# A change to a kernel

A Trainium2 kernel in Tile for eight cores. Each change is traced through the code before it is run; then its result is given, and at the end why.

## The inputs

From the reference program:

~~~python
kernel_name = 'mk_adj_ffn_d1_adj_r2_57984c'
~~~

The reference program's inputs, by name, type and shape, before any split over the cores:

~~~text
x: bfloat16 [4096, 128]
adj: bfloat16 [4096, 4096]
L0_gnn_kernel: bfloat16 [128, 128]
L0_gnn_bias: bfloat16 [128]
L0_gnn_beta: bfloat16 [4096]
L0_ffn_Wr: bfloat16 [128, 64]
L0_ffn_br: bfloat16 [64]
L0_ffn_W1: bfloat16 [64, 128, 256]
L0_ffn_b1: bfloat16 [64, 256]
L0_ffn_W2: bfloat16 [64, 256, 128]
L0_ffn_b2: bfloat16 [64, 128]
~~~

## The kernel

This version passes the check below.

~~~python
from concourse import mybir, bass
from concourse.libnrt import PhysicalAddress, get_dma_mask_from_physical, logical_to_physical_core_id
from concourse.masks import make_identity, make_upper_triangular
A = mybir.AluOpType
F = mybir.ActivationFunctionType
bf = mybir.dt.bfloat16
i32 = mybir.dt.int32
f32 = mybir.dt.float32
u32 = mybir.dt.uint32
C = 16
YW = 130
def input_shard_spec():
    rows = ("core_a", "core_b", "hbm")
    return {"x": (rows, None), "adj": (rows, None), "L0_gnn_beta": (rows,)}
def kernel(tc, ins, outs):
    nc = tc.nc
    out = outs[0]
    groups = [list(range(8))]
    with (
        tc.sbuf_pool(name="const", bufs=1) as cst,
        tc.sbuf_pool(name="work", bufs=1) as sb,
        tc.psum_pool(name="ps", bufs=1) as ps,
    ):
        gk = cst.tile([128, 128], bf, name="gk")
        x_lin = sb.tile([128, 4, 128], bf, name="x_lin")
        x_own = sb.tile([128, 4, 128], bf, name="x_own")
        adj = [sb.tile([128, 4096], bf, name=f"adj{t}") for t in range(2)]
        av = ins["adj"][0:256, :].rearrange("(p t) j -> p t j", t=2)
        def load_adj(q, t, h):
            q.dma_start(out=adj[t][:, h * 2048:(h + 1) * 2048], in_=av[:, t, h * 2048:(h + 1) * 2048])
        nc.scalar.dma_start(out=gk[:], in_=ins["L0_gnn_kernel"][:, :])
        nc.sync.dma_start(out=x_lin[:], in_=ins["x"].rearrange("(b p) f -> p b f", p=128))
        nc.scalar.preload_act_table_set("natural_log_exp_and_others")
        load_adj(nc.sync, 0, 0)
        nc.sync.dma_start(out=x_own[:].rearrange("p (h t) f -> p h t f", t=2), in_=ins["x"].rearrange("(h p t) f -> p h t f", h=2, t=2))
        beta_bf = cst.tile([128, 4], bf, name="beta_bf")
        nc.sync.dma_start(out=beta_bf[:].rearrange("p (h t) -> p h t", t=2), in_=ins["L0_gnn_beta"].rearrange("(h p t) -> p h t", h=2, t=2))
        wr_bf = cst.tile([128, 64], bf, name="wr_bf")
        nc.sync.dma_start(out=wr_bf[:], in_=ins["L0_ffn_Wr"][:, :])
        load_adj(nc.sync, 0, 1)
        nc.sync.dma_start(out=adj[1][:, 0:512], in_=av[:, 1, 0:512])
        gb = cst.tile([128, 128], bf, name="gb")
        def small_loads():
            nc.vector.memset(gb[0:1, 0:1], 0.0)
            nc.sync.dma_start(out=gb[:], in_=ins["L0_gnn_bias"][:].unsqueeze(0).to_broadcast([128, 128]))
            nc.sync.dma_start(out=br_bf[:], in_=ins["L0_ffn_br"][:].unsqueeze(0).to_broadcast([128, 64]))
            nc.sync.dma_start(out=b1r[:], in_=ins["L0_ffn_b1"][own8, :])
            nc.sync.dma_start(out=b2r[:], in_=ins["L0_ffn_b2"][own8, :])
        br_bf = cst.tile([128, 64], bf, name="br_bf")
        b1r = cst.tile([8, 256], bf, name="b1r")
        b2r = cst.tile([8, 128], bf, name="b2r")
        w1 = [cst.tile([128, n, 256], bf, name=f"w1{k}") for k, n in enumerate((2, 6))]
        w2 = cst.tile([128, 8, 2, 128], bf, name="w2")
        sp_pid = nc.sync.partition_id()
        own8 = bass.ds(sp_pid * 8, 8)
        act_pid = nc.scalar.partition_id()
        def load_w1():
            nc.scalar.dma_start(out=w1[0][:], in_=ins["L0_ffn_W1"][bass.ds(act_pid * 8, 2), :, :].rearrange("e d h -> d e h"))
        def load_w2():
            nc.gpsimd.memset(w1[1][0:1, 0, 0:1], 0.0)
            nc.gpsimd.memset(w2[0:1, 0, 0, 0:1], 0.0)
            nc.sync.dma_start(out=w1[1][:], in_=ins["L0_ffn_W1"][bass.ds(sp_pid * 8 + 2, 6), :, :].rearrange("e d h -> d e h"))
            nc.sync.dma_start(out=w2[:], in_=ins["L0_ffn_W2"][own8, :, :].rearrange("e (p k) f -> p e k f", k=2))
        tailb = ps.tile([128, 4, 128], f32, name="tailb")
        turn = [0]
        own_tail = []
        def tail(w=128, b=0):
            if b == 2:
                if not own_tail:
                    own_tail.append(ps.tile([128, 4, 128], f32, name="pt", bufs=3))
                t = own_tail[0]
            else:
                t = tailb
            turn[0] += 1
            return t[:, turn[0] % 4, 0:w]
        def bank():
            return ps.tile([128, 512], f32, name="acc", bufs=2)
        warm = cst.tile([128, 128], bf, name="warm")
        idb = cst.tile([128, 128], bf, name="idb")
        eps = cst.tile([128, 1], f32, name="eps")
        cen = cst.tile([128, 128], bf, name="cen")
        idf = cst.tile([128, 128], f32, name="idf")
        tri = cst.tile([128, 128], bf, name="tri")
        iota_e = cst.tile([128, 64], f32, name="iota_e")
        iota_e1 = cst.tile([1, 64], f32, name="iota_e1")
        iota_c = cst.tile([128, 8, C, 8], bf, name="iota_c")
        ysend = sb.tile([128, 4, YW], bf, name="ysend")
        yself = sb.tile([128, 4, YW], bf, name="yself")
        def spin(n):
            idle = bank()
            for i in range(n):
                nc.tensor.matmul(idle[:, 0:128], lhsT=warm[:], rhs=warm[:], start=True, stop=True)
        def constants():
            nc.vector.memset(warm[:], 0.0)
            make_identity(nc, idb[:])
            nc.vector.memset(eps[:], 1e-5)
            nc.vector.memset(one[:], 1.0)
            nc.vector.memset(ysend[:, :, 128:YW], 1.0)
            for h in range(2):
                nc.gpsimd.memset(ev[h][:], 0.0)
            nc.vector.memset(yself[:, :, 128:YW], 1.0)
            spin(16)
            nc.vector.tensor_scalar(cen[:], idb[:], -1.0 / 128, None, op0=A.add)
        def more_constants():
            nc.gpsimd.tensor_copy(idf[:], idb[:])
            make_upper_triangular(nc, tri[:])
            nc.gpsimd.iota(iota_c[:], [[0, 8], [1, C], [0, 8]], base=1, channel_multiplier=0, allow_small_or_imprecise_dtypes=True)
            nc.gpsimd.iota(iota_e1[:], [[1, 64]], base=1, channel_multiplier=0, allow_small_or_imprecise_dtypes=True)
            nc.gpsimd.iota(iota_e[:], [[1, 64]], base=0, channel_multiplier=0, allow_small_or_imprecise_dtypes=True)
        def rstd_of(out_ap, var_ap):
            nc.scalar.activation(out_ap, var_ap, F.Ln, bias=eps[:, 0:1])
            nc.scalar.activation(out_ap, out_ap, F.Exp, scale=-0.5)
        yall = sb.tile([128, 8, 4 * YW], bf, name="yall")
        mk = lambda n: [sb.tile([128, 8, 2, C, 8], bf, name=f"{n}{h}") for h in range(2)]
        rx, sx, ry, sy = mk("rx"), mk("sx"), mk("ry"), mk("sy")
        ob = [sb.tile([128, 2, 128], bf, name=f"ob{h}") for h in range(2)]
        ev = [sb.tile([128, 8, 256], bf, name=f"ev{h}") for h in range(2)]
        flat = lambda t: t[:].rearrange("p r t c e -> p r (t c e)")
        xb = sb.tile([128, 4, 128], f32, name="xb")
        mv = sb.tile([128, 12, 2], f32, name="mv")
        rs = sb.tile([128, 12], f32, name="rs")
        kh = cst.tile([128, 128], bf, name="kh")
        kl = cst.tile([128, 128], bf, name="kl")
        wrc = cst.tile([128, 64], f32, name="wrc")
        xT = sb.tile([128, 512], bf, name="xT")
        def times_k(dst, cols, scale):
            pks = [ps.tile([128, 512], f32, name=n, bufs=2)[:, 0:128] for n in ("mm", "mm", "acc", "acc")]
            for b, pk in enumerate(pks):
                nc.tensor.matmul(pk, lhsT=cols(b), rhs=kh[:], start=True, stop=False)
            for b in (0, 2, 1, 3):
                nc.tensor.matmul(pks[b], lhsT=cols(b), rhs=kl[:], start=False, stop=True)
            for b, pk in enumerate(pks):
                if b >= 2:
                    nc.scalar.activation(dst[:, b, 0:128], pk, F.Copy, scale=scale[:, b:b + 1])
                else:
                    nc.vector.tensor_scalar(dst[:, b, 0:128], pk, scale[:, b:b + 1], None, op0=A.mult)
        def four_stats(src, k):
            st = sb.tile([128, 4, 6], f32, name="st4", bufs=2)
            for b in range(4):
                nc.vector.bn_stats(st[:, b, :], src[:, b, :])
            for b in range(4):
                nc.vector.bn_aggr(mv[:, k + b, :], st[:, b, :])
        def own():
            pxT = ps.tile([128, 4, 128], bf, name="pt", bufs=3)
            pkc = tail()
            for b in range(4):
                nc.tensor.transpose(pxT[:, b, :], x_lin[:, b, :], idb[:])
            nc.tensor.matmul(pkc, lhsT=cen[:], rhs=gk[:], start=True, stop=True)
            nc.scalar.copy(xT[:], pxT[:].rearrange("p b q -> p (b q)"))
            st = sb.tile([128, 4, 6], f32, name="st4", bufs=2)
            for b in range(4):
                nc.vector.bn_stats(st[:, b, :], x_lin[:, b, :])
            nc.vector.tensor_copy(kh[:], pkc)
            for b in range(4):
                nc.vector.bn_aggr(mv[:, b, :], st[:, b, :])
            nc.vector.tensor_tensor(kl[:], pkc, kh[:], op=A.subtract)
            rstd_of(rs[:, 0:4], mv[:, 0:4, 1])
            times_k(ysend, lambda b: xT[:, b * 128:(b + 1) * 128], rs[:, 0:4])
        def own_self():
            four_stats(x_own, 8)
            rstd_of(rs[:, 8:12], mv[:, 8:12, 1])
            times_k(yself, lambda b: xT[:].rearrange("f (h p t) -> f h t p", h=2, t=2)[:, b // 2, b % 2, :], rs[:, 8:12])
        beta = cst.tile([128, 4], f32, name="beta")
        br = cst.tile([128, 64], f32, name="br")
        dbeta = cst.tile([128, 4, 128], bf, name="dbeta")
        def own_rest():
            pw = tail(64)
            nc.tensor.matmul(pw, lhsT=cen[:], rhs=wr_bf[:], start=True, stop=True)
            nc.vector.tensor_copy(beta[:], beta_bf[:])
            for b in range(4):
                nc.vector.tensor_scalar(dbeta[:, b, :], idb[:], beta[:, b:b + 1], None, op0=A.mult)
            nc.vector.tensor_copy(wrc[:], pw)
            for b in range(4):
                nc.vector.tensor_tensor(xb[:, b, :], x_own[:, b, :], gb[:], op=A.add)
            nc.vector.tensor_copy(br[:], br_bf[:])
        aT = [sb.tile([128, 32, 128], bf, name=f"aT{t}") for t in range(2)]
        aT1 = sb.tile([128, 32, 256], bf, name="aTh")
        def T(b, g, dve):
            pt = ps.tile([128, 8, 128], bf, name="pt", bufs=3)
            for k in range(8):
                n = g * 8 + k
                nc.tensor.transpose(pt[:, k, :], adj[b][:, n * 128:(n + 1) * 128], idb[:])
            if dve:
                nc.vector.tensor_copy(aT[b][:, g * 8:(g + 1) * 8, :], pt[:])
            else:
                nc.scalar.copy(aT[b][:, g * 8:(g + 1) * 8, :], pt[:])
        def transposed_load(g):
            nc.sync.dma_start_transpose(aT1[:, g * 8:(g + 1) * 8, :], ins["adj"][256:512, g * 1024:(g + 1) * 1024])
        x1 = sb.tile([128, 4, 128], f32, name="x1")
        zb = sb.tile([128, 4, 128], bf, name="zb")
        sc = sb.tile([128, 4], f32, name="sc")
        ms = sb.tile([128, 4], f32, name="ms")
        S = [sb.tile([128, 8, C, 8], bf, name=f"S{b}") for b in range(4)]
        SG = [sb.tile([128, 8, C, 8], bf, name=f"SG{b}") for b in range(4)]
        m8 = sb.tile([128, 4, 8], f32, name="m8")
        lg = sb.tile([128, 4, 64], f32, name="lg")
        oh = sb.tile([128, 4, 2, 64], bf, name="oh")
        gt = sb.tile([128, 4, 64], bf, name="gt")
        gt2 = sb.tile([128, 4, 2, 64], bf, name="gt2")
        g = sb.tile([128, 3, 4], f32, name="g")
        gg = sb.tile([128, 4, 2], f32, name="gg")
        i8 = sb.tile([128, 4, 8], u32, name="i8")
        idx = sb.tile([128, 4, 2], f32, name="idx")
        one = cst.tile([128, 1], f32, name="one")
        sel = sb.tile([128, 4, 64], bf, name="sel")
        posm = sb.tile([128, 4, 64], bf, name="posm")
        accs = {}
        def Q(b, q):
            if q == 0:
                accs[b] = bank()
            pa = accs[b][:, 0:129]
            for n in range(q * 8, q * 8 + 8):
                r, c = divmod(n, 4)
                w = aT[b][:, n, :] if b < 2 else aT1[:, n, :].rearrange("p (q t) -> p t q", t=2)[:, b - 2, :]
                nc.tensor.matmul(pa, lhsT=w, rhs=yall[:, r, c * YW:c * YW + 129], start=(n == 0), stop=False)
            if q == 3:
                nc.tensor.matmul(pa, lhsT=dbeta[:, b, :], rhs=yself[:, b, 0:129], start=False, stop=True)
        def s0a(b):
            s0r(b), s0x(b)
        def s0r(b):
            nc.vector.reciprocal(sc[:, b:b + 1], accs[b][:, 128:129])
        def s0x(b):
            pa = accs.pop(b)
            nc.vector.scalar_tensor_tensor(x1[:, b, :], pa[:, 0:128], sc[:, b:b + 1], xb[:, b, :], op0=A.mult, op1=A.add)
        sts = {}
        def s0b(b):
            sts[b] = sb.tile([128, 6], f32, name="st", bufs=4)
            nc.vector.bn_stats(sts[b][:], x1[:, b, :])
        def s0c(b):
            nc.vector.bn_aggr(mv[:, 4 + b, :], sts.pop(b)[:])
        def s0(b):
            s0a(b), s0b(b), s0c(b)
        def over_slots(ap):
            return ap.rearrange("p (r e) -> p r e", r=8).unsqueeze(2).to_broadcast([128, 8, C, 8])
        pls = {}
        def s1a(b):
            pz = tail(128, b)
            nc.tensor.transpose(pz, x1[:, b, :], idf[:])
            pls[b] = sb.tile([128, 128], f32, name="xT1", bufs=2)
            nc.scalar.copy(pls[b][:], pz)
        def s1b(b):
            k = 4 + b
            rstd_of(rs[:, k:k + 1], mv[:, k, 1:2])
        def zs(b):
            k = 4 + b
            nc.gpsimd.tensor_scalar(zb[:, b, :], x1[:, b, :], mv[:, k, 0:1], rs[:, k:k + 1], op0=A.subtract, op1=A.mult)
        def zshift(b):
            k = 4 + b
            nc.gpsimd.tensor_scalar(ms[:, b:b + 1], mv[:, k, 0:1], rs[:, k:k + 1], -1.0, op0=A.mult, op1=A.mult)
        def zs_act(b):
            k = 4 + b
            nc.scalar.activation(zb[:, b, :], x1[:, b, :], F.Identity, bias=ms[:, b:b + 1], scale=rs[:, k:k + 1])
        def s1(b):
            s1a(b), s1b(b), zs(b)
        def s2a(b):
            pl = tail(64, b)
            nc.tensor.matmul(pl, lhsT=pls.pop(b)[:], rhs=wrc[:], start=True, stop=True)
            pls[b] = pl
        def s2b(b):
            k = 4 + b
            nc.vector.scalar_tensor_tensor(lg[:, b, :], pls.pop(b), rs[:, k:k + 1], br[:], op0=A.mult, op1=A.add)
        def s2c(b):
            nc.vector.max(m8[:, b, :], lg[:, b, :])
        def s2d(b):
            nc.vector.tensor_scalar(sel[:, b, :], lg[:, b, :], m8[:, b, 1:2], None, op0=A.is_ge)
        def s2(b):
            s2a(b), s2b(b), s2c(b), s2d(b)
        def s3a(b):
            pr = tail(64, b)
            nc.tensor.matmul(pr, lhsT=tri[:], rhs=sel[:, b, :], start=True, stop=True)
            pls[b] = pr
        def s3b(b):
            nc.vector.tensor_tensor(posm[:, b, :], pls.pop(b), sel[:, b, :], op=A.mult)
        def s3c(b, rr=slice(0, 8)):
            nc.vector.tensor_tensor(S[b][:, rr], iota_c[:, rr], over_slots(posm[:, b, :])[:, rr], op=A.is_equal)
        def s3(b):
            s3a(b), s3b(b), s3c(b)
        def s4(b, on_dve=(False, False)):
            h, t = divmod(b, 2)
            for g in range(2):
                pd = bank() if b == 3 else ps.tile([128, 512], f32, name="mm", bufs=2)
                nc.tensor.matmul(pd[:], lhsT=zb[:, b, :],
                                 rhs=S[b][:, g * 4:(g + 1) * 4].rearrange("p r c e -> p (r c e)"), start=True, stop=True)
                d = sx[h][:, g * 4:(g + 1) * 4, t].rearrange("p r c e -> p r (c e)")
                if on_dve[g]:
                    nc.vector.tensor_copy(d, pd[:].rearrange("p (r f) -> p r f", r=4))
                else:
                    nc.scalar.copy(d, pd[:].rearrange("p (r f) -> p r f", r=4))
        G = [sb.tile([128, 8, 128], bf, name=f"G{b}") for b in range(4)]
        def pick(h, eng):
            bs = slice(2 * h, 2 * h + 2)
            for b in (2 * h, 2 * h + 1):
                nc.vector.max_index(i8[:, b, :], m8[:, b, :], lg[:, b, :])
            eng.tensor_copy(idx[:, bs], i8[:, bs, 0:2])
            eng.tensor_tensor(
                oh[:, bs].rearrange("p t k e -> p (t k) e"),
                iota_e[:].unsqueeze(1).to_broadcast([128, 4, 64]),
                idx[:, bs].rearrange("p t k -> p (t k)").unsqueeze(2).to_broadcast([128, 4, 64]),
                op=A.is_equal,
            )
            nc.vector.tensor_tensor(g[:, 0, bs], m8[:, bs, 1], m8[:, bs, 0], op=A.subtract)
        def gates(h):
            gate_lo(h), gate_ln(h), gate_hi(h)
        def gate_lo(h):
            bs = slice(2 * h, 2 * h + 2)
            nc.scalar.activation(g[:, 1, bs], g[:, 0, bs], F.Exp)
        def gate_ln(h):
            bs = slice(2 * h, 2 * h + 2)
            nc.scalar.activation(g[:, 2, bs], g[:, 1, bs], F.Ln, bias=one[:, 0:1])
        def gate_hi(h):
            bs = slice(2 * h, 2 * h + 2)
            nc.scalar.activation(gg[:, bs, 0], g[:, 2, bs], F.Exp, scale=-1.0)
            nc.gpsimd.tensor_tensor(gg[:, bs, 1], g[:, 1, bs], gg[:, bs, 0], op=A.mult)
            nc.gpsimd.tensor_tensor(
                gt2[:, bs].rearrange("p t k e -> p (t k) e"),
                oh[:, bs].rearrange("p t k e -> p (t k) e"),
                gg[:, bs].rearrange("p t k -> p (t k)").unsqueeze(2).to_broadcast([128, 4, 64]),
                op=A.mult,
            )
            nc.gpsimd.tensor_tensor(gt[:, bs], gt2[:, bs, 0, :], gt2[:, bs, 1, :], op=A.add)
        def gated(b, eng, rr=slice(0, 8)):
            eng.tensor_tensor(SG[b][:, rr], S[b][:, rr], over_slots(gt[:, b, :])[:, rr], op=A.mult)
        pgs = {}
        def gate_turned(b, rr=range(8)):
            if b not in pgs:
                pgs[b] = ps.tile([128, 8, 128], bf, name="tailb") if b in (0, 1, 3) else ps.tile([128, 8, 128], bf, name="pt", bufs=3)
            for r in rr:
                nc.tensor.transpose(pgs[b][:, r, :], SG[b][:, r].rearrange("p c e -> p (c e)"), idb[:])
        def gate_out(b, eng):
            pg = pgs.pop(b)
            if eng is nc.scalar:
                eng.copy(G[b][:], pg[:])
            else:
                eng.tensor_copy(G[b][:], pg[:])
        def prep_gate(b, eng):
            gate_turned(b), gate_out(b, eng)
        bT = cst.tile([128, 3, 8], f32, name="bT")
        def biases():
            pb = ps.tile([128, 3, 8], bf, name="pt", bufs=3)
            for k in range(2):
                nc.tensor.transpose(pb[:, k, :], b1r[:].rearrange("e (h k) -> e k h", k=2)[:, k, :], idb[0:8, 0:8])
            nc.tensor.transpose(pb[:, 2, :], b2r[:], idb[0:8, 0:8])
            nc.vector.tensor_copy(bT[:], pb[:])
        hTs = {}
        phs = {}
        def EA(h, e, act):
            EAm(h, e), EAe(h, e, act)
        def EAm(h, e):
            mvg = rx[h][:, :, :, :, e].rearrange("p r t c -> p (r t c)")
            ph = ps.tile([128, 2, 256], f32, name="pt", bufs=3)
            w1e = w1[e > 1][:, e - 2 * (e > 1), :].rearrange("p (m k) -> p k m", k=2)
            for k in range(2):
                nc.tensor.matmul(ph[:, k, :], lhsT=w1e[:, k, :], rhs=mvg, start=True, stop=True)
            phs[h, e] = ph
        def EAe(h, e, act):
            ph = phs.pop((h, e))
            hT = sb.tile([128, 2, 256], bf, name="hT", bufs=6)
            for k in range(2):
                if act:
                    nc.scalar.activation(hT[:, k, :], ph[:, k, :], F.Relu, bias=bT[:, k, e:e + 1])
                else:
                    nc.vector.tensor_scalar(hT[:, k, :], ph[:, k, :], bT[:, k, e:e + 1], 0.0, op0=A.add, op1=A.max)
            hTs[h, e] = hT
        def EB(h, e, act, beside=None):
            hT = hTs.pop((h, e))
            whole = bank() if e % 2 else ps.tile([128, 512], f32, name="mm", bufs=2)
            py, pf = whole[:, 0:256], whole[:, 256:257]
            for k in range(2):
                nc.tensor.matmul(py, lhsT=w2[:, e, k, :], rhs=hT[:, k, :], start=(k == 0), stop=(k == 1))
            if beside:
                beside(pf)
            d = sy[h][:, :, :, :, e].rearrange("p r t c -> p (r t c)")
            if not act:
                nc.vector.tensor_scalar(d, py, bT[:, 2, e:e + 1], None, op0=A.add)
            else:
                nc.scalar.activation(d, py, F.Identity, bias=bT[:, 2, e:e + 1])
            if beside is sum_tokens:
                nc.vector.tensor_copy(excess[:], pf)
            return pf
        ybs = {}
        def CT(b, split=True):
            h, t = divmod(b, 2)
            yb = sb.tile([128, 8, 128], bf, name="yb", bufs=2)
            parts = []
            for name, bufs, rr in (("pt", 3, range(0, 5)), ("mm", 2, range(5, 8))) if split else (("pt", 3, range(0, 8)),):
                py = ps.tile([128, len(rr), 128], bf, name=name, bufs=bufs)
                for j, r in enumerate(rr):
                    nc.tensor.transpose(py[:, j, :], ry[h][:, r, t].rearrange("p c e -> p (c e)"), idb[:])
                parts.append(py)
            ybs[b] = yb, parts
        def CE(b):
            yb, parts = ybs[b]
            if len(parts) == 1:
                nc.vector.tensor_copy(yb[:], parts[0][:])
            else:
                nc.vector.tensor_copy(yb[:, 0:5, :], parts[0][:])
                nc.scalar.copy(yb[:, 5:8, :], parts[1][:])
            ybs[b] = yb
        def set_flag(pf):
            nc.vector.tensor_scalar(flag[:], pf[0:1], 1.0, None, op0=A.min)
        pos = {}
        def CM(b):
            pos[b] = po = bank()[:, 0:128]
            yb = ybs.pop(b)
            for i, r in enumerate(range(8)):
                nc.tensor.matmul(po, lhsT=G[b][:, r, :], rhs=yb[:, r, :], start=(i == 0), stop=(i == 7))
        def CA(b):
            h, t = divmod(b, 2)
            nc.vector.tensor_tensor(ob[h][:, t, :], pos.pop(b), x1[:, b, :], op=A.add)
        cmax = sb.tile([1, 64], f32, name="cmax")
        ov = sb.tile([1, 64], f32, name="ov")
        past = sb.tile([128, 256], bf, name="past")
        excess = sb.tile([128, 1], f32, name="excess")
        flag = sb.tile([1, 1], i32, name="flag")
        cnt = sb.tile([1, 1], f32, name="cnt")
        nov = sb.tile([1, 1], i32, name="nov")
        def counts():
            pc = bank()[0:1, 0:256]
            nc.tensor.matmul(pc, lhsT=tri[:, 127:128], rhs=sel[:].rearrange("p b e -> p (b e)"), start=True, stop=True)
            return pc
        def find_overflow():
            nc.gpsimd.tensor_scalar(past[:], posm[:].rearrange("p b e -> p (b e)"), -float(C), 0.0, op0=A.add, op1=A.max)
        def sum_tokens(pf):
            for k in range(2):
                nc.tensor.matmul(pf, lhsT=past[:, k * 128:(k + 1) * 128], rhs=tri[:, 127:128], start=(k == 0), stop=(k == 1))
        def sum_all(pf):
            nc.tensor.matmul(pf[0:1], lhsT=excess[:], rhs=one[:], start=True, stop=True)
        def overflow(some):
            with tc.If(some > 0):
                nc.vector.tensor_reduce(cmax[:], counts().rearrange("p (b e) -> p e b", b=4), axis=mybir.AxisListType.X, op=A.max)
                nc.vector.scalar_tensor_tensor(ov[:], cmax[:], C + 0.5, iota_e1[:], op0=A.is_gt, op1=A.mult)
                nc.vector.tensor_scalar(cmax[:], cmax[:], C + 0.5, None, op0=A.is_gt)
                nc.vector.tensor_reduce(cnt[:], cmax[:], axis=mybir.AxisListType.X, op=A.add)
                nc.vector.tensor_copy(nov[:], cnt[:])
                n = nc.values_load(nov[:], min_val=0, max_val=64)
                gov = sb.tile([128, 4, 64], f32, name="gov")
                zT = sb.tile([128, 512], bf, name="zT")
                pz = ps.tile([128, 4, 128], bf, name="acc", bufs=2)
                for b in range(4):
                    nc.tensor.transpose(pz[:, b, :], zb[:, b, :], idb[:])
                nc.vector.tensor_copy(zT[:], pz[:].rearrange("p b q -> p (b q)"))
                nc.vector.scalar_tensor_tensor(gov[:], posm[:], C + 0.5, gt[:], op0=A.is_gt, op1=A.mult)
                with tc.For_i(0, n, 1):
                    top = sb.tile([1, 8], f32, name="top")
                    topb = sb.tile([1, 1], bf, name="topb")
                    at = sb.tile([1, 1], i32, name="at")
                    nc.vector.max(top[:], ov[:])
                    nc.vector.tensor_copy(topb[:], top[:, 0:1])
                    nc.vector.tensor_scalar(at[:], top[:, 0:1], -1.0, None, op0=A.add)
                    nc.vector.scalar_tensor_tensor(ov[:], ov[:], top[:, 0:1], ov[:], op0=A.is_lt, op1=A.mult)
                    e = nc.values_load(at[:], engines=[mybir.EngineType.SP], min_val=0, max_val=63)
                    u1 = sb.tile([128, 256], bf, name="u1")
                    u2 = sb.tile([128, 2, 128], bf, name="u2")
                    c1b = sb.tile([128, 2], bf, name="c1b")
                    c1 = sb.tile([128, 2], f32, name="c1")
                    c2 = sb.tile([128, 128], bf, name="c2")
                    nc.sync.dma_start(out=u1[:], in_=ins["L0_ffn_W1"][bass.ds(e, 1), :, :].rearrange("o d h -> d (o h)"))
                    nc.sync.dma_start(out=u2[:], in_=ins["L0_ffn_W2"][bass.ds(e, 1), :, :].rearrange("o (p k) f -> p (o k) f", k=2))
                    nc.sync.dma_start(out=c1b[:], in_=ins["L0_ffn_b1"][bass.ds(e, 1), :].rearrange("o (p k) -> p (o k)", k=2))
                    nc.sync.dma_start(out=c2[:], in_=ins["L0_ffn_b2"][bass.ds(e, 1), :].to_broadcast([128, 128]))
                    pe = bank()[:, 0:1]
                    col = sb.tile([128, 1], f32, name="col")
                    nc.tensor.matmul(pe, lhsT=tri[0:1, :], rhs=topb[:], start=True, stop=True)
                    nc.vector.tensor_scalar(col[:], pe, -1.0, None, op0=A.add)
                    one_e = sb.tile([128, 64], f32, name="one_e")
                    mine = sb.tile([128, 4, 64], f32, name="mine")
                    wt = sb.tile([128, 4], f32, name="wt")
                    nc.vector.tensor_scalar(one_e[:], iota_e[:], col[:, 0:1], None, op0=A.is_equal)
                    nc.vector.tensor_tensor(mine[:], gov[:], one_e[:].unsqueeze(1).to_broadcast([128, 4, 64]), op=A.mult)
                    nc.vector.tensor_reduce(wt[:], mine[:], axis=mybir.AxisListType.X, op=A.add)
                    nc.vector.tensor_copy(c1[:], c1b[:])
                    hO = sb.tile([128, 2, 512], bf, name="hO")
                    u1k = u1[:].rearrange("p (m k) -> p k m", k=2)
                    for k in range(2):
                        ph = bank()
                        nc.tensor.matmul(ph[:], lhsT=u1k[:, k, :], rhs=zT[:], start=True, stop=True)
                        nc.scalar.activation(hO[:, k, :], ph[:], F.Relu, bias=c1[:, k:k + 1])
                    py = ps.tile([128, 4, 128], f32, name="acc", bufs=2)
                    for b in range(4):
                        for k in range(2):
                            nc.tensor.matmul(py[:, b, :], lhsT=hO[:, k, b * 128:(b + 1) * 128], rhs=u2[:, k, :], start=(k == 0), stop=(k == 1))
                    yO = sb.tile([128, 4, 128], f32, name="yO")
                    nc.vector.tensor_tensor(yO[:], py[:], c2[:].unsqueeze(1).to_broadcast([128, 4, 128]), op=A.add)
                    for b in range(4):
                        nc.vector.scalar_tensor_tensor(x1[:, b, :], yO[:, b, :], wt[:, b:b + 1], x1[:, b, :], op0=A.mult, op1=A.add)
        E = mybir.EngineType
        D, ACT = False, True
        def gather(cc, dst, src, s):
            inc = cc.remote_dma_broadcast_einops(dst, src, remote_sem=cc.sems[s], repeat="R p f -> S p R f")
            cc.wait_inc(cc.sems[s], inc, acquire=[dst])
        def to_first(cc, dst, src, s):
            for arm in tc.SwitchCoreId([E.Pool], n=128):
                rank = arm.logical % 8
                chip = arm.logical - rank
                phys = [logical_to_physical_core_id(chip + r, arm.node_id_4) for r in range(8)]
                masks = [get_dma_mask_from_physical(p, phys[0]) for p in phys]
                pa = PhysicalAddress.from_phys(phys[0], node_id=arm.node_id_4)
                cc.remote_dma(dst[:, rank, :], src, remote_sem=cc.sems[s], pid=pa.pnc, routing_id=pa.rid, dma_engine_mask=masks[rank])
                if rank == 0:
                    cc.wait_inc(cc.sems[s], sum(m.bit_count() for m in masks), acquire=[dst])
        def a2a(cc, dst, src, s):
            inc = cc.remote_dma_broadcast_einops(flat(dst), flat(src), remote_sem=cc.sems[s], rearrange="R p S f -> S p R f")
            cc.wait_inc(cc.sems[s], inc, acquire=[flat(dst)])
        with tc.manual_schedule(engines={E.PE, E.DVE, E.Activation, E.Pool, E.SP}):
            with tc.collective(replica_groups=groups, shared_outs=[yall[:]], sems=1) as ca:
                constants()
                own()
                small_loads()
                gather(ca, yall[:], ysend[:].rearrange("p b f -> p (b f)"), 0)
            T(0, 0, True)
            own_self()
            nc.scalar.dma_start(out=adj[1][:, 512:2048], in_=av[:, 1, 512:2048])
            T(0, 1, False)
            T(0, 2, True), T(0, 3, False)
            load_w1()
            more_constants()
            own_rest()
            nc.sync.dma_start_transpose(aT[1][:, 16:32, :], av[:, 1, 2048:4096])
            for g4 in range(4):
                transposed_load(g4)
            spin(10)
            for q in range(4):
                Q(0, q)
            s0(0)
            T(1, 0, True)
            s1(0)
            T(1, 1, False)
            Q(1, 0)
            s2(0)
            Q(1, 2), Q(1, 1), Q(1, 3)
            s3a(0)
            Q(2, 0)
            s3b(0)
            s0(1)
            s1(1)
            s3c(0)
            Q(3, 0)
            s2a(1)
            s4(0, (False, False))
            s2b(1), s2c(1), s2d(1)
            Q(2, 1)
            s3(1)
            biases()
            Q(3, 1), Q(2, 2)
            pick(0, nc.vector)
            s4(1, (False, True))
            Q(3, 2)
            with tc.collective(
                replica_groups=groups,
                shared_outs=[flat(rx[0]), flat(rx[1]), flat(ry[0]), flat(ry[1]), ev[0][:], ev[1][:]],
                sems=6,
            ) as cc:
                a2a(cc, rx[0], sx[0], 0)
                load_w2()
                gates(0)
                lo, hi = slice(0, 4), slice(4, 8)
                Q(2, 3)
                s0a(2)
                Q(3, 3)
                s0r(3), s0b(2), s0x(3), s0c(2), s0b(3)
                s1a(2), s1b(2)
                s0c(3)
                gated(0, nc.gpsimd, lo)
                zs(2)
                s2a(2)
                s1a(3), s1b(3)
                zshift(3)
                gated(0, nc.gpsimd, hi)
                EA(0, 0, ACT)
                s2a(3)
                s2b(2), s2c(2), s2d(2), s2b(3)
                EAm(0, 1)
                s3a(2)
                s2c(3), s3b(2), s2d(3), s3c(2, lo)
                EAe(0, 1, ACT)
                zs_act(3)
                s3a(3)
                EA(0, 2, ACT)
                s3c(2, hi), s3b(3), s3c(3, lo), s3c(3, hi)
                s4(2, (False, True))
                EAm(0, 3)
                s4(3, (False, True))
                EAm(0, 4)
                gate_turned(0)
                gated(1, nc.gpsimd)
                a2a(cc, rx[1], sx[1], 1)
                for n in range(2, 14):
                    if n > 4:
                        EAm(n // 8, n % 8)
                    if n > 2:
                        EAe(n // 8, n % 8, n % 2 == 0)
                    if n == 3:
                        gate_out(0, nc.vector)
                    if n == 8:
                        gate_hi(1)
                        gated(2, nc.gpsimd)
                    if n == 13:
                        set_flag(pf)
                    if 2 < n < 13:
                        pf = EB((n - 3) // 8, (n - 3) % 8, n not in (3, 9, 11), {9: sum_tokens, 12: sum_all}.get(n))
                    if n == 3:
                        pick(1, nc.vector)
                        find_overflow()
                    if n == 6:
                        gate_lo(1)
                    if n == 7:
                        gate_ln(1)
                        gate_turned(1)
                    if n == 10:
                        a2a(cc, ry[0], sy[0], 2)
                        gated(3, nc.gpsimd)
                EA(1, 6, ACT)
                EB(1, 2, ACT)
                EA(1, 7, D)
                EB(1, 3, ACT)
                EB(1, 4, D)
                EB(1, 5, ACT)
                gate_turned(2, range(0, 4))
                EB(1, 6, D)
                EB(1, 7, ACT)
                a2a(cc, ry[1], sy[1], 3)
                CT(0, False)
                CT(1)
                overflow(nc.values_load(flag[:], min_val=0, max_val=1))
                CE(0)
                gate_out(1, nc.scalar)
                CE(1)
                gate_turned(2, range(4, 8))
                CM(0)
                gate_out(2, nc.scalar)
                prep_gate(3, nc.vector)
                CM(1)
                CA(0), CA(1)
                ovw = out.rearrange("(r h p t) f -> h p r (t f)", r=8, h=2, t=2)
                to_first(cc, ev[0][:], ob[0][:].rearrange("p b f -> p (b f)"), 4)
                with tc.If(sp_pid == 0):
                    nc.sync.dma_start(out=ovw[0], in_=ev[0][:])
                CT(2), CE(2)
                CT(3), CE(3)
                CM(2), CM(3)
                CA(2), CA(3)
                to_first(cc, ev[1][:], ob[1][:].rearrange("p b f -> p (b f)"), 5)
                with tc.If(sp_pid == 0):
                    nc.sync.dma_start(out=ovw[1], in_=ev[1][:])
~~~

## The check

Each version is built for the chip and then run in the instruction-level simulator with its race detector on. The run must end, and the outputs must be finite and agree with the reference within bounds. A version can fail by a data race, a semaphore race, a deadlock, NaN or inf, wrong values, a read of memory that it has not written, or a refusal by the build. The simulator fills memory that was never written with NaN and refuses most reads of bytes that still belong to an earlier tile. Tile gives a tile its slot at its first write; tiles of one tag take their slots in the order in which the code first writes them, while other ready work may be reordered; a deadlock over slots is found when the kernel is built. The race detector takes semaphore waits and drains, with what follows from them, as order. Queue order serves between TensorE's matmuls and transposes, except in the row-tile case below; on another engine it does not order a compute instruction's write after an earlier compute instruction's read, whatever the distance. It also counts as data races, when nothing orders them, two engines on one PSUM bank and 32-partition quadrant, reads included; two matmuls from different row tiles of one tiling mode into one bank and quadrant; and two Pool instructions in which different Q7 cores both read or both write the same 16 partitions, the cores being counted from each operand's start partition. A wait on an engine's compute instruction covers its earlier compute instructions. Most reads of SBUF or PSUM bytes last written under another tensor's name are refused, padding included.

## Change 1, to the kernel above

~~~diff
--- before.py
+++ after.py
@@ -287,18 +287,24 @@
                 else:
                     nc.scalar.copy(d, pd[:].rearrange("p (r f) -> p r f", r=4))
         G = [sb.tile([128, 8, 128], bf, name=f"G{b}") for b in range(4)]
-        def pick(h, eng):
+        def pick(h):
+            pick_idx(h), pick_f32(h), pick_hot(h)
+        def pick_idx(h):
             bs = slice(2 * h, 2 * h + 2)
             for b in (2 * h, 2 * h + 1):
                 nc.vector.max_index(i8[:, b, :], m8[:, b, :], lg[:, b, :])
-            eng.tensor_copy(idx[:, bs], i8[:, bs, 0:2])
-            eng.tensor_tensor(
+            nc.vector.tensor_tensor(g[:, 0, bs], m8[:, bs, 1], m8[:, bs, 0], op=A.subtract)
+        def pick_f32(h):
+            bs = slice(2 * h, 2 * h + 2)
+            nc.vector.tensor_copy(idx[:, bs], i8[:, bs, 0:2])
+        def pick_hot(h):
+            bs = slice(2 * h, 2 * h + 2)
+            nc.vector.tensor_tensor(
                 oh[:, bs].rearrange("p t k e -> p (t k) e"),
                 iota_e[:].unsqueeze(1).to_broadcast([128, 4, 64]),
                 idx[:, bs].rearrange("p t k -> p (t k)").unsqueeze(2).to_broadcast([128, 4, 64]),
                 op=A.is_equal,
             )
-            nc.vector.tensor_tensor(g[:, 0, bs], m8[:, bs, 1], m8[:, bs, 0], op=A.subtract)
         def gates(h):
             gate_lo(h), gate_ln(h), gate_hi(h)
         def gate_lo(h):
@@ -542,7 +548,7 @@
             s3(1)
             biases()
             Q(3, 1), Q(2, 2)
-            pick(0, nc.vector)
+            pick(0)
             s4(1, (False, True))
             Q(3, 2)
             with tc.collective(
@@ -591,21 +597,26 @@
                         EAe(n // 8, n % 8, n % 2 == 0)
                     if n == 3:
                         gate_out(0, nc.vector)
-                    if n == 8:
-                        gate_hi(1)
-                        gated(2, nc.gpsimd)
+                    if n == 5:
+                        pick_f32(1)
+                    if n == 6:
+                        pick_hot(1)
                     if n == 13:
                         set_flag(pf)
                     if 2 < n < 13:
                         pf = EB((n - 3) // 8, (n - 3) % 8, n not in (3, 9, 11), {9: sum_tokens, 12: sum_all}.get(n))
                     if n == 3:
-                        pick(1, nc.vector)
+                        pick_idx(1)
                         find_overflow()
+                    if n == 4:
+                        gate_lo(1)
+                    if n == 5:
+                        gate_ln(1)
                     if n == 6:
-                        gate_lo(1)
+                        gate_hi(1)
                     if n == 7:
-                        gate_ln(1)
                         gate_turned(1)
+                        gated(2, nc.gpsimd)
                     if n == 10:
                         a2a(cc, ry[0], sy[0], 2)
                         gated(3, nc.gpsimd)
~~~

### Trace

1. The diff, hunk by hunk.
 - Hunk 1 splits `pick(h, eng)` into `pick_idx`, `pick_f32` and `pick_hot`, all on VectorE, with `pick(h)` as a wrapper. Buffers: `i8`, `m8`, `lg`, `idx`, `oh`, `iota_e`, `g`. The subtract into `g[:, 0, bs]` moves ahead of the `idx` copy.
 - Hunk 2 makes `pick(0, nc.vector)` into `pick(0)`.
 - Hunk 3, in `for n in range(2, 14)`: `pick(1, ...)` at n=3 becomes `pick_idx(1)`, with `pick_f32(1)` at n=5 and `pick_hot(1)` at n=6. `gate_lo(1)` moves 6→4, `gate_ln(1)` 7→5, `gate_hi(1)` 8→6, and `gated(2, nc.gpsimd)` 8→7. Buffers: `g`, `gg`, `oh`, `gt2`, `gt`, `S[2]`, `SG[2]`. No pool tag, PSUM tile, shape or explicit semaphore is altered.

2. Names in hunk 1. `pick_idx` uses `bs`, `i8`, `m8`, `lg`, `g`. Does `g` mean the tile? `g = sb.tile([128, 3, 4], f32, name="g")` stands in the enclosing scope. The local `g` of `s4` and the parameter of `T` belong to those functions, and `for g4` at the top uses another name. `pick_f32` and `pick_hot` each define their own `bs`. `eng` no longer appears in any body, and both former callers of `pick` are in the diff. No missing name.

3. `pick(0)`. The order is now max_index b=0, max_index b=1, `g[:, 0, 0:2]` subtract, `idx[:, 0:2]` copy, `oh[:, 0:2]` compare. The subtract reads only `m8[:, 0:2, 0..1]`, written by `s2c(0)` and `s2c(1)` earlier. `s2(0)` and `s2b(1), s2c(1), s2d(1)` both precede. The copy still follows the max_index writes it reads, and the compare follows the copy. `gates(0)` comes afterwards and reads `g[:, 0, 0:2]` and `oh[:, 0:2]`. Every producer precedes its consumer.

4. The loop for h=1, traced by hand with the order of tests in the body: EAm, EAe, gate_out, pick_f32, pick_hot, set_flag, EB, pick_idx, gate_lo, gate_ln, gate_hi, gate_turned, then n=10.
 - n=2: nothing runs, since EAm needs n>4, EAe n>2.
 - n=3: `EAe(0,3)` on VectorE, `gate_out(0)`, `EB(0,0)` on VectorE, then `pick_idx(1)` writes `i8[:, 2]`, `i8[:, 3]`, `g[:, 0, 2:4]`. `find_overflow` is on Pool.
 - n=4: `EAe(0,4)` and `EB(0,1)` on ScalarE, then `gate_lo(1)` reads `g[:, 0, 2:4]`, writes `g[:, 1, 2:4]`.
 - n=5: `EAm(0,5)`, `EAe(0,5)`, `pick_f32(1)` writes `idx[:, 2:4]` from `i8[:, 2:4, 0:2]`, `EB(0,2)`, `gate_ln(1)` writes `g[:, 2, 2:4]`.
 - n=6: `pick_hot(1)` writes `oh[:, 2:4]`, `EB(0,3)`, then `gate_hi(1)`: ScalarE writes `gg[:, 2:4, 0]`, Pool writes `gg[:, 2:4, 1]`, `gt2[:, 2:4]`, `gt[:, 2:4]`.
 - n=7: `gate_turned(1)` on TensorE, `gated(2)` on Pool reads `S[2]` and `gt[:, 2]`.
 - n=10: `a2a(cc, ry[0], ...)`, `gated(3)` reads `gt[:, 3]`.
 - n=13: `EAe(1,5)` and `set_flag(pf)`, as before.

5. Could `gate_hi(1)` at n=6 read `oh` before it is written? In that trip the `if n == 6: pick_hot(1)` block stands above EB, and the `gate_hi(1)` block below it. The write is recorded first, so a VectorE-to-Pool wait follows from the dependency. Had `gate_hi(1)` stayed above `pick_hot(1)`, Pool would have read unwritten `oh`; it does not.

6. Same-engine chains. VectorE writes `i8`, then `idx`, then `oh`; ScalarE writes `g[:, 1]`, `g[:, 2]`, `gg`. The Trainium skill warns on its VectorE page that the pipeline flush does not make a read-after-write on the same engine safe without a semaphore. None of these instructions is inside `tile_critical`, and `tc.manual_schedule` with its engine set is the setting of the whole kernel; Tile derives the waits from tile accesses, for same-engine pairs too. `pick_f32` and `pick_hot` are ordinary tile accesses, so they get them. Splitting a chain only adds distance between links.

7. Write after read. Do the moved writes reach bytes still read for h=0? `bs` is 2:4 for h=1, 0:2 for h=0. `gated(1, nc.gpsimd)` before the loop reads `gt[:, 1]`, while `gate_hi(1)` writes `gt[:, 2:4]`. `gg`, `gt2`, `oh`, `idx` are disjoint likewise. `g[:, k, bs]` is disjoint in its last dimension. `SG[2]` and `SG[3]` are single tiles per block, written once; `SG[2]` is first read by `gate_turned(2, range(0, 4))` after the loop. No new overlap.

8. Pool order. Before: `find_overflow`, three operations of `gate_hi(1)`, `gated(2)`, the n=10 exchange, `gated(3)`. After: the same sequence, since Pool's items at n=8 moved to n=6 and n=7 and nothing of Pool stood between. Neighbouring Pool instructions read and write operands starting at partition 0, so each Q7 core meets only its own 16 partitions. The GPSIMD hazard between cores does not arise.

9. ScalarE order. The three activations now precede some EAe and EB work. Can a cycle form? `gate_lo(1)` waits on VectorE's n=3 subtract, which stands behind `EAe(0,3)`, `gate_out(0)`, and the n=3 `EB` on VectorE; these wait on TensorE transposes and matmuls recorded earlier. `gate_hi(1)`'s ScalarE part needs only `g[:, 2]`. Each wait points to an earlier recorded instruction, so these waits cannot close a loop.

10. Slots. `hT` (6), `pt` (3), `acc` and `mm` (2 each) are first written by EAm, EAe and EB, whose order is untouched. `tailb` has one slot: `pgs[0]` is read out by `gate_out(0)` at n=3, then `pgs[1]` is written at n=7, as before. `gate_turned(1)` reads `SG[1]`, made by `gated(1, nc.gpsimd)` ahead of the loop. `gated(2)` in the same trip writes `SG[2]`, another tile. No slot wait is new.

11. PSUM and operand legality. The moved operations touch SBUF alone, so no bank pairing is added on purpose. Timing shifts elsewhere could bring two engines together on one bank only where no dependency orders them, and Tile serializes a same-bank pair of two engines. All operands start at partition 0, so `pick_hot`'s two SBUF inputs share a quadrant. Dtypes are the old ones: u32 to f32 copy, f32 compare into bf16.

12. Cross-core part. The exchanges use `cc.sems[0]` to `[5]` with unchanged send and wait places. `shared_outs` names `rx`, `ry`, `ev`; none of the moved buffers is among them. The n=10 exchange of `sy[0]` needs `EB(0,7)`, recorded at n=10 above it. Unchanged.

13. Values and late readers. `overflow` reads `gt` and `posm` after the loop, with `gt[:, 2:4]` complete from n=6. Exp and Ln stay in the preloaded `natural_log_exp_and_others` set, which the Trainium skill's ScalarE page lists with both functions. The formulas are unchanged.

14. Weighing. The riskiest new access is Pool's read of `oh[:, 2:4]` in `gate_hi(1)` in the same trip that writes it. It closes because `if n == 6: pick_hot(1)` is above EB and `gate_hi(1)` below. The next is `gate_lo(1)` at n=4 on `g[:, 0, 2:4]`, closed by the subtract now inside `pick_idx(1)` at n=3. No fault was found; the forecast is a pass.

Verdict before the run: it passes the check (chance of passing: 95 in 100).

### Result

The version passed the check.

## Why change 1 passed

A near version read memory that it had not written, or went out of bounds:

~~~text
concourse.bass_interp.WorkerFailure: Worker process crashed during simulation: 1 (exit code 1), 2 (exit code 1), 3 (exit code 1), 4 (exit code 1), 5 (exit code 1), 6 (exit code 1), 7 (exit code 1), 8 (exit code 1)
Worker 1 raised RuntimeError: Attempt to read data for sbuf tensor oh_182 (id: 71) accessed memory that's uninitialized
(The other workers' errors are in this exception's `raised`, and on stderr.)
~~~

From that version to this one:

~~~diff
--- before.py
+++ after.py
@@ -600,5 +600,5 @@
                     if n == 5:
                         pick_f32(1)
-                    if n == 7:
+                    if n == 6:
                         pick_hot(1)
                     if n == 13:
~~~

The split could most easily have broken at `oh[:, 2:4]`. `pick_hot(1)` writes it on VectorE, and `gate_hi(1)` reads it on Pool to form `gt2`, now in the same trip, n=6. Tile draws a dependency from the order in which the code records accesses, so the write must be recorded before the read. In that trip `if n == 6: pick_hot(1)` stands above the `EB` call, and the block that calls `gate_hi(1)` stands below it. The read therefore waits for the compare.

The near version had `if n == 7:` over `pick_hot(1)`. There `gate_hi(1)` at n=6 is recorded in the trip before the write, so no wait can tie the read to it, and `oh[:, 2:4]` has no earlier writer: `pick(0)` fills only `oh[:, 0:2]`. Its message names that tensor: "sbuf tensor oh_182 (id: 71) accessed memory that's uninitialized". The message gives no instruction, but the code has only one reader of `oh`, the `gt2` multiply in `gate_hi`.

The other links hold the same way: `pick_idx(1)` at n=3 precedes `gate_lo(1)` at n=4 and `pick_f32(1)` at n=5, and `gate_hi(1)` at n=6 precedes `gated(2, nc.gpsimd)` at n=7. The deciding rule comes from the code's recording order together with the near version's message.

On a chip. No chip run of this version is shown, and a pass in the simulator leaves that open.

The trace in hindsight. Step 5 decided it: it placed `pick_hot(1)` above `gate_hi(1)` inside trip n=6 and said that the opposite order would make Pool read unwritten `oh`, which the near version's run confirms. Step 4's table of trips supports it.

Step 9 is right that the n=3 subtract stands behind "the n=3 `EB` on VectorE": `EB(0, 0, ...)` gets `act` from `n not in (3, 9, 11)`, False at n=3, so its engine is VectorE. Step 8's Pool sequence also recounts: `find_overflow`, `gate_hi(1)`, `gated(2)`, the exchange, `gated(3)`. 

The pass settles, for the simulator, the doubt over ScalarE waits in step 9 and PSUM timing in step 11.

To carry over. When a helper is split and its parts are moved to different trips of an unrolled loop, list each part's trip and its place within the trip, and check that every tile slice is written in recorded order before the first consumer reads it.
